# A change to a kernel

A Trainium2 kernel in Tile for eight cores. Each change is traced through the code before it is run; then its result is given, and at the end why.

## The inputs

From the reference program:

~~~python
kernel_name = 'mk_adaln_d1_jaxref_r8_d2fa8e'
~~~

The reference program's inputs, by name, type and shape, before any split over the cores:

~~~text
L0_attn_x: bfloat16 [2, 512, 256]
L0_attn_w_qkv: bfloat16 [256, 768]
L0_attn_w_o: bfloat16 [256, 256]
L0_attn_dw1: bfloat16 [256, 1, 4, 128]
L0_attn_qkw: bfloat16 [1, 4, 128, 4, 16]
L0_attn_dd_w: bfloat16 [256, 1, 64]
L0_ffn_router_w: bfloat16 [256, 8]
L0_ffn_gate_w: bfloat16 [8, 256, 256]
L0_ffn_up_w: bfloat16 [8, 256, 256]
L0_ffn_down_w: bfloat16 [8, 256, 256]
L0_ffn_shared_gate_w: bfloat16 [256, 256]
L0_ffn_shared_up_w: bfloat16 [256, 256]
L0_ffn_shared_down_w: bfloat16 [256, 256]
L0_c: bfloat16 [2, 256]
L0_wmod: bfloat16 [256, 1536]
~~~

## The kernel

This version passes the check below.

~~~python
import numpy as np
from concourse import mybir, bass
from concourse.libnrt import PhysicalAddress, get_dma_mask_from_physical, logical_to_physical_core_id
F32 = mybir.dt.float32
F16 = mybir.dt.float16
BF = mybir.dt.bfloat16
U32 = mybir.dt.uint32
ACTF = mybir.ActivationFunctionType
ALU = mybir.AluOpType
AX = mybir.AxisListType
POOL = mybir.EngineType.Pool
NODE = 128
def input_shard_spec():
    return {"L0_attn_x": ("core_a", ("core_b", "hbm"), None), "L0_c": ("core_a", None)}
def peers(arm):
    base = (arm.logical - arm.logical % 8) % NODE
    return arm.logical % 8, [
        logical_to_physical_core_id(base + r, arm.node_id_4, trn_type="TRN2") for r in range(8)
    ]
def send(src_phys, dst_phys, mask, src, dst, sem):
    legal = get_dma_mask_from_physical(src_phys, dst_phys)
    mask &= legal
    pa = PhysicalAddress.from_phys(dst_phys)
    return bass.RemoteDMATransfer(
        dma_engine_mask=mask, srcs=[src], dsts=[bass.Dst(dst, rid=pa.rid, pnc=pa.pnc, write_sem=sem)]
    )
def bc(ap, axis, n):
    u = ap.unsqueeze(axis)
    shape = list(u.shape)
    shape[axis] = n
    return u.to_broadcast(shape)
def kernel(tc, ins, outs):
    nc = tc.nc
    with (
        tc.sbuf_pool(name="sb", bufs=1) as sb,
        tc.sbuf_pool(name="wk", bufs=2) as wk,
        tc.sbuf_pool(name="wk4", bufs=4) as wk4,
        tc.psum_pool(name="ps", bufs=1) as ps,
    ):
        got = [
            sb.tile([128, 4, 768], F16, name="rq"),
            sb.tile([128, 4, 128], F16, name="rA"),
            sb.tile([128, 4, 128], F16, name="rB"),
            sb.tile([128, 4, 256], F16, name="ro"),
            sb.tile([128, 8, 256], BF, name="fin"),
        ]
        zz = sb.tile([128, 512], F16, name="zz")
        ones = sb.tile([128, 128], F32, name="ones")
        nc.gpsimd.memset(ones[:], 1.0)
        nc.vector.memset(got[4][:, 0:5, :], 0.0)
        nc.gpsimd.memset(got[4][:, 5:8, :], 0.0)
        nc.vector.memset(zz[:], 0.0)
        with tc.collective(replica_groups=[list(range(8))], shared_outs=[t[:] for t in got], sems=5) as cc:
            with tc.manual_schedule():
                body(tc, nc, cc, ins, outs, sb, wk, wk4, ps, got, zz, ones)
def body(tc, nc, cc, ins, outs, sb, wk, wk4, ps, got, zz, ones):
    pe, dve, act, pool, sp = nc.tensor, nc.vector, nc.scalar, nc.gpsimd, nc.sync
    rq, rA, rB, ro, fin = got
    x, c = ins["L0_attn_x"], ins["L0_c"]
    psL = lambda: ps.tile([128, 512], F32, tag="L", bufs=3, name="psL")
    psU = lambda: ps.tile([128, 512], F32, tag="U", bufs=2, name="psU")
    psO = lambda: ps.tile([128, 512], F32, tag="O", bufs=2, name="psO")
    psM = lambda: ps.tile([128, 512], F32, tag="M", bufs=1, name="psM")
    xt = sb.tile([128, 256], BF, name="xt")
    cT = sb.tile([128, 2], BF, name="cT")
    wmod = sb.tile([128, 2, 1536], BF, name="wmod")
    dw1 = sb.tile([128, 2, 512], BF, name="dw1")
    wqkv = sb.tile([128, 2, 768], BF, name="wqkv")
    qkw = sb.tile([128, 4, 64], BF, name="qkw")
    ddw = sb.tile([128, 2, 64], BF, name="ddw")
    wo = sb.tile([128, 2, 256], BF, name="wo")
    rw = sb.tile([128, 2, 8], BF, name="rw")
    wmv = ins["L0_wmod"][:, :].rearrange("(k p) f -> p k f", p=128)
    sp.dma_start(out=xt[:], in_=x[0])
    with nc.allow_non_contiguous_dma(reason="tiny"):
        act.dma_start(out=cT[:], in_=c[0].rearrange("(k p) -> p k", p=128))
    sp.dma_start(out=wmod[:, :, 0:512], in_=wmv[:, :, 0:512])
    act.dma_start(out=dw1[:], in_=ins["L0_attn_dw1"][:, :, :, :].rearrange("(k p) g c f -> p k (g c f)", p=128))
    sp.dma_start(out=wqkv[:], in_=ins["L0_attn_w_qkv"][:, :].rearrange("(k p) f -> p k f", p=128))
    with nc.allow_non_contiguous_dma(reason="small rows"):
        sp.dma_start(out=qkw[:], in_=ins["L0_attn_qkw"][0].rearrange("c k i n -> k c (i n)"))
        sp.dma_start(out=ddw[:], in_=ins["L0_attn_dd_w"][:, 0, :].rearrange("(k p) m -> p k m", p=128))
        sp.dma_start(out=rw[:], in_=ins["L0_ffn_router_w"][:, :].rearrange("(k p) f -> p k f", p=128))
    sp.dma_start(out=wo[:], in_=ins["L0_attn_w_o"][:, :].rearrange("(k p) f -> p k f", p=128))
    sp.dma_start(out=wmod[:, :, 512:1536], in_=wmv[:, :, 512:1536])
    def warm(n, cols=512):
        t = psM()
        for _ in range(n):
            pe.matmul(t[:, 0:cols], lhsT=zz[:, 0:128], rhs=zz[:, 0:cols], start=True, stop=True)
    warm(6)
    mhalf = sb.tile([128, 4], F32, name="mhalf")
    id32 = sb.tile([128, 128], F32, name="id32")
    idf = sb.tile([128, 128], F16, name="idf")
    idb = sb.tile([128, 128], BF, name="idb")
    cm = sb.tile([128, 128], BF, name="cm")
    iot = sb.tile([128, 8], F32, name="iot")
    onef = sb.tile([128, 128], F16, name="onef")
    scr = sb.tile([128, 1], F32, name="scr")
    Sel = sb.tile([128, 8, 128], F16, name="Sel")
    pool.memset(mhalf[:], -0.5)
    sel = dict(pattern=[[-1, 128]], base=0, channel_multiplier=1)
    pool.affine_select(out=id32[:], in_=ones[:], compare_op=ALU.is_equal, fill=0.0, **sel)
    act.activation(scr[:], ones[:, 0:1], ACTF.Gelu_apprx_tanh)
    pool.memset(cm[:], 0.0)
    pool.affine_select(out=cm[:], in_=cm[:], compare_op=ALU.is_ge, fill=-1.0e30, **sel)
    pool.iota(iot[:], pattern=[[1, 8]], base=0, channel_multiplier=0, allow_small_or_imprecise_dtypes=True)
    pool.memset(onef[:], 1.0)
    sq = sb.tile([128, 4, 2, 17], F32, name="sq")
    pool.memset(sq[:, :, :, 16:17], 16e-6)
    dve.tensor_copy(idf[:], id32[:])
    dve.tensor_copy(idb[:], id32[:])
    dve.tensor_copy(Sel[:].rearrange("p a (h n) -> p a h n", n=16), bc(idf[:].rearrange("p (a n) -> p a n", n=16), 2, 8))
    def ln_stats(src, nm):
        st = sb.tile([128, 6], F32, name=nm + "st")
        mv = sb.tile([128, 2], F32, name=nm + "mv")
        rs = sb.tile([128, 1], F32, name=nm + "rs")
        dve.bn_stats(st[:], src)
        dve.bn_aggr(mv[:], st[:])
        dve.tensor_scalar(rs[:], mv[:, 1:2], 1e-5, None, ALU.add)
        pool.tensor_tensor(rs[:], rs[:], mhalf[:, 0:1], ALU.pow)
        return mv, rs
    mv1, rs1 = ln_stats(xt[:], "a")
    th = sb.tile([128, 2], F32, name="th")
    ch = sb.tile([128, 2], F32, name="ch")
    s32 = sb.tile([128, 2], F32, name="s32")
    r1 = sb.tile([128, 2], F32, name="r1")
    sp3 = sb.tile([128, 2, 3], BF, name="sp3")
    act.activation(th[:], cT[:], ACTF.Tanh, scale=0.5)
    dve.tensor_scalar(ch[:], cT[:], 0.5, None, ALU.mult)
    dve.scalar_tensor_tensor(s32[:], th[:], 1.0, ch[:], ALU.add, ALU.mult)
    dve.tensor_copy(sp3[:, :, 0], s32[:])
    xn = sb.tile([128, 256], F32, name="xn")
    dve.tensor_sub(sp3[:, :, 1], s32[:], sp3[:, :, 0])
    dve.tensor_scalar(xn[:], xt[:], mv1[:, 0:1], rs1[:], ALU.subtract, ALU.mult)
    dve.tensor_sub(r1[:], s32[:], sp3[:, :, 0])
    dve.tensor_sub(sp3[:, :, 2], r1[:], sp3[:, :, 1])
    modc = sb.tile([128, 12], F32, name="modc")
    pm = psU()
    for blk in range(4):
        for k in range(2):
            pe.matmul(pm[:, blk * 2 : blk * 2 + 2], lhsT=wmod[:, k, blk * 128 : blk * 128 + 128], rhs=sp3[:, k, 0:2],
                      start=k == 0, stop=k == 1)
    ptk = [psL(), psL()]
    for k in range(2):
        pe.transpose(ptk[k][:, 0:128], xn[:, k * 128 : (k + 1) * 128], id32[:])
    dve.tensor_reduce(modc[:, 0:4], pm[:, 0:8].rearrange("p (a b) -> p a b", b=2), AX.X, ALU.add)
    dve.tensor_scalar(modc[:, 2:4], modc[:, 2:4], 1.0, None, ALU.add)
    sa, ca, sb2, cb = modc[:, 0:2], modc[:, 2:4], modc[:, 6:8], modc[:, 8:10]
    hT = sb.tile([128, 2, 128], F16, name="hT")
    act.activation(hT[:, 0, :], ptk[0][:, 0:128], ACTF.Identity, bias=sa[:, 0:1], scale=ca[:, 0:1])
    dve.tensor_scalar(hT[:, 1, :], ptk[1][:, 0:128], ca[:, 1:2], sa[:, 1:2], ALU.mult, ALU.add)
    warm(2)
    wqk = sb.tile([128, 2, 2, 256], BF, name="wqk")
    for a in range(2):
        for k in range(2):
            (pool, dve)[k].tensor_copy(wqk[:, k, a, :].rearrange("p (h n) -> p h n", n=16),
                                       wqkv[:, k, a * 256 : a * 256 + 256].rearrange("p (n h) -> p h n", h=16))
    dwh = sb.tile([128, 4, 128], F16, name="dwh")
    for a in range(2):
        pt = psL()
        for ci in range(2):
            c0 = (2 * a + ci) * 128
            for k in range(2):
                pe.matmul(pt[:, ci * 128 : (ci + 1) * 128], lhsT=dw1[:, k, c0 : c0 + 128], rhs=hT[:, k, :],
                          start=k == 0, stop=k == 1)
        act.activation(dwh[:, 2 * a : 2 * a + 2, :].rearrange("p a t -> p (a t)"), pt[:, 0:256], ACTF.Gelu_apprx_tanh)
    wd = [psU(), psU()]
    pdd = psO()
    for k in range(2):
        pe.matmul(pdd[:, 0:64], lhsT=hT[:, k, :], rhs=ddw[:, k, :], start=k == 0, stop=k == 1)
    pv = psL()
    for k in range(2):
        pe.matmul(pv[:, 0:256], lhsT=hT[:, k, :], rhs=wqkv[:, k, 512:768].rearrange("p (n h) -> p h n", h=16),
                  start=k == 0, stop=k == 1)
    for ci in range(4):
        pe.matmul(wd[ci // 2][:, ci % 2 * 64 : ci % 2 * 64 + 64], lhsT=dwh[:, ci, :], rhs=qkw[:, ci, :],
                  start=True, stop=True)
    pay = sb.tile([128, 768], F16, name="pay")
    pqk = [psL(), psL()]
    for which in range(2):
        for j in range(2):
            for k in range(2):
                pe.matmul(pqk[which][:, j * 128 : (j + 1) * 128], lhsT=wqk[:, k, which, 128 * j : 128 * j + 128],
                          rhs=hT[:, k, :], start=k == 0, stop=k == 1)
    warm(8)
    dd = sb.tile([128, 2, 2, 16], F32, name="dd")
    act.activation(dd[:].rearrange("p a b m -> p (a b m)"), pdd[:, 0:64], ACTF.Tanh)
    act.copy(pay[:, 512:768], pv[:, 0:256])
    act.activation(pay[:, 0:256], pqk[0][:, 0:256], ACTF.Copy, scale=0.25)
    act.copy(pay[:, 256:512], pqk[1][:, 0:256])
    def exchange(i, src, to=(0, 1, 2, 3)):
        for arm in tc.SwitchCoreId([POOL], n=4 * NODE):
            me, phys = peers(arm)
            gg, b = me % 4, me // 4
            cc.remote_dma_fused([
                send(phys[me], phys[b * 4 + j], 0xF << (4 * j), src(j), got[i][:, gg, :], cc.sems[i].sem)
                for j in to
            ])
    W = [w[:, 0:128].rearrange("p (c i n) -> p c i n", i=4, n=16) for w in wd]
    Am = sb.tile([128, 4, 2, 2, 64], F16, name="Am")
    ss = sb.tile([128, 4, 2], F32, name="ss")
    rr = sb.tile([128, 4, 2], F32, name="rr")
    w1 = sb.tile([128, 4, 2, 16], F32, name="w1")
    w2 = sb.tile([128, 4, 2, 16], F32, name="w2")
    pr = [[sb.tile([128, 2, 16, 16], F32, name=f"pr{a}{i}") for i in range(2)] for a in range(2)]
    tt = sb.tile([128, 2, 256], F32, name="tt")
    def rms(a):
        cs = slice(2 * a, 2 * a + 2)
        dve.tensor_copy(w1[:, cs], W[a][:, :, 0:2, :])
        dve.tensor_mul(sq[:, cs, :, 0:16], w1[:, cs], w1[:, cs])
        dve.tensor_reduce(ss[:, cs], sq[:, cs], AX.X, ALU.add)
        for i in (1, 0):
            pool.tensor_tensor(rr[:, cs, i], ss[:, cs, i], mhalf[:, 0:2], ALU.pow)
        dve.tensor_scalar(w2[:, cs], W[a][:, :, 2:4, :], 4.0, None, ALU.mult)
    def outer(a, i):
        cs = slice(2 * a, 2 * a + 2)
        u1, u2 = w1[:, cs, i, :], w2[:, cs, i, :]
        o_, i_ = (u2, u1) if a == 0 else (u1, u2)
        dve.tensor_mul(pr[a][i][:], bc(o_, 3, 16), bc(i_, 2, 16))
    def mix(a):
        for ci in range(2):
            act.activation(tt[:, ci, :], pr[a][1][:, ci].rearrange("p m n -> p (m n)"), ACTF.Copy,
                           scale=rr[:, 2 * a + ci, 1:2])
            dg = tt[:, ci, 0:256:17]
            pool.tensor_add(dg, dg, dd[:, a, ci])
            dve.scalar_tensor_tensor(Am[:, :, a, ci, :], pr[a][0][:, ci].rearrange("p (g m) n -> p g (m n)", g=4),
                                     rr[:, 2 * a + ci, 0:1], tt[:, ci, :].rearrange("p (g f) -> p g f", g=4),
                                     ALU.mult, ALU.add)
    exchange(0, lambda j: pay[:])
    rms(0)
    dve.tensor_scalar(dd[:, :, 0, :], dd[:, :, 0, :], 1.0, None, ALU.add)
    outer(0, 1)
    outer(0, 0)
    mix(0)
    AT = sb.tile([128, 4, 128], F16, name="AT")
    pa = [psL(), psL()]
    for j in range(4):
        pe.matmul(pa[j // 2][:, j % 2 * 128 : j % 2 * 128 + 128], lhsT=Am[:, j, 0].rearrange("p c f -> p (c f)"),
                  rhs=idf[:], start=True, stop=True)
    warm(10)
    act.copy(AT[:, 0:2].rearrange("p j t -> p (j t)"), pa[0][:, 0:256])
    act.activation(scr[:], ones[:, 0:1], ACTF.Exp)
    dve.tensor_copy(AT[:, 2:4].rearrange("p j t -> p (j t)"), pa[1][:, 0:256])
    exchange(1, lambda j: AT[:, j, :])
    rms(1)
    outer(1, 1)
    outer(1, 0)
    mix(1)
    exchange(2, lambda j: Am[:, j, 1].rearrange("p c f -> p (c f)"))
    cc.wait_inc(cc.sems[0], 16, acquire=[rq[:]])
    cc.wait_inc(cc.sems[1], 16, acquire=[rA[:]])
    qT = lambda r, j: rq[:, r, j * 128 : (j + 1) * 128]
    kT = lambda r, j: rq[:, r, 256 + j * 128 : 384 + j * 128]
    kT_ = lambda n, j: rq[:, 0:n, 256 + j * 128 : 384 + j * 128]
    vv = lambda r: rq[:, r, 512:768]
    kx = sb.tile([128, 2, 4, 512], F16, name="kx")
    qx = [sb.tile([128, 2, 4, 128], F16, name=f"qx{r}") for r in range(4)]
    vx = [sb.tile([128, 4, 256], F16, name=f"vx{r}") for r in range(4)]
    op = sb.tile([128, 4, 256], F16, name="op")
    ats = {}
    def selp(r, ci, ps_=psM, on_dve=False):
        pa = ps_()
        for m in range(4):
            pe.matmul(pa[:, m * 128 : (m + 1) * 128], lhsT=Sel[:, ci * 4 + m, :], rhs=rA[:, r, :],
                      start=True, stop=True)
        at = wk4.tile([128, 4, 128], F16, name="at")
        (dve.tensor_copy if on_dve else act.copy)(at[:].rearrange("p m t -> p (m t)"), pa[:])
        ats[r, ci] = at
    def mult(r, ci, eng1=dve):
        src, dst = ((qT, qx[r][:, :, :, :]), (kT, kx[:, :, :, r * 128 : (r + 1) * 128]))[ci]
        for j in range(2):
            (eng1 if j else dve).tensor_mul(dst[:, j], bc(src(r, j), 1, 4), ats[r, ci][:])
    def buildv(r, n, eng):
        eng.tensor_mul(
            vx[r][:, n, :].rearrange("p (h m) -> p h m", m=16),
            vv(r).rearrange("p (h m) -> p h m", m=16), bc(rB[:, r, 64 + n * 16 : 80 + n * 16], 1, 16))
    class Item:
        pass
    plan = [(0, (0, 1), 0), (1, (0, 1), 1), (1, (2, 3), 1)] + [(2, (n,), 2) for n in range(4)]
    plan += [(3, (n,), 3) for n in range(4)] + [(0, (2, 3), 4)]
    part0 = sb.tile([128, 256], F16, name="part0")
    items = []
    for i, (r, hs_, g) in enumerate(plan):
        t = Item()
        t.r, t.hs, t.g, t.na = r, hs_, g, len(hs_)
        t.ext, t.nb, t.w = (r + 1) * 128, r + 1, (r + 1) * 128 * len(hs_)
        t.first = i == 0 or plan[i - 1][2] != g
        t.last = i == len(plan) - 1 or plan[i + 1][2] != g
        items.append(t)
    def logits(t):
        t.pl = psL()
        for a, n in enumerate(t.hs):
            c0 = a * t.ext
            for j in range(2):
                pe.matmul(t.pl[:, c0 : c0 + t.ext], lhsT=qx[t.r][:, j, n, :], rhs=kT_(t.nb, j), start=j == 0, stop=False)
            for j in range(2):
                pe.matmul(t.pl[:, c0 : c0 + t.ext], lhsT=qT(t.r, j), rhs=kx[:, j, n, 0 : t.ext], start=False, stop=False)
            pe.matmul(t.pl[:, c0 + t.r * 128 : c0 + t.ext], lhsT=idb[:], rhs=cm[:], start=False, stop=True)
        t.ng = wk4.tile([128, 2], F32, name="ng")
        t.su = wk4.tile([128, 2], F32, name="su")
        t.P = wk4.tile([128, 512], F16, name="P")
    def rowmax(t):
        dve.tensor_reduce(t.ng[:, 0 : t.na], t.pl[:, 0 : t.w].rearrange("p (a s) -> p a s", a=t.na), AX.X, ALU.max,
                          negate=True)
    def expo(t):
        for a in range(t.na):
            cs = slice(a * t.ext, (a + 1) * t.ext)
            act.activation(t.P[:, cs], t.pl[:, cs], ACTF.Exp, bias=t.ng[:, a : a + 1], scale=1.0,
                           accum_out=t.su[:, a : a + 1])
    def diag(t):
        ri = wk4.tile([128, 2], F32, name="ri")
        dve.reciprocal(ri[:, 0 : t.na], t.su[:, 0 : t.na])
        t.dg = wk4.tile([128, 2, 128], F16, name="dg")
        pool.affine_select(out=t.dg[:, 0 : t.na, :], in_=bc(ri[:, 0 : t.na], 2, 128), compare_op=ALU.is_equal,
                           fill=0.0, pattern=[[0, t.na], [-1, 128]], base=0, channel_multiplier=1)
    def transp(t):
        pp = psM()
        for a in range(t.na):
            for b in range(t.nb):
                bs = slice(a * t.ext + b * 128, a * t.ext + (b + 1) * 128)
                pe.matmul(pp[:, bs], lhsT=t.P[:, bs], rhs=t.dg[:, a, :], start=True, stop=True)
        t.PT = wk4.tile([128, 512], F16, name="PT")
        act.copy(t.PT[:, 0 : t.w], pp[:, 0 : t.w])
    def pv_(t):
        t.pu = psU()
        t.o = psO()[:, 0:256] if t.first else items[items.index(t) - 1].o
        if t.g == 4:
            pe.matmul(t.o, lhsT=idf[:], rhs=part0[:], start=True, stop=False)
        for a, n in enumerate(t.hs):
            for b in range(t.nb):
                bs = slice(a * t.ext + b * 128, a * t.ext + (b + 1) * 128)
                pe.matmul(t.pu[:, a * 256 : a * 256 + 256], lhsT=t.PT[:, bs], rhs=vv(b), start=b == 0, stop=b == t.nb - 1)
                for j in range(2):
                    js = slice(j * 128, (j + 1) * 128)
                    pe.matmul(t.o[:, js], lhsT=vx[b][:, n, js], rhs=t.PT[:, bs],
                              start=t.first and a == 0 and b == 0 and j == 0 and t.g != 4, stop=False)
    def zmul(t):
        t.Z = wk4.tile([128, 2, 256], F16, name="Z")
        n0 = t.hs[0]
        dve.tensor_mul(
            t.Z[:, 0 : t.na, :].rearrange("p a (h m) -> p a h m", m=16),
            t.pu[:, 0 : t.na * 256].rearrange("p (a h m) -> p a h m", a=t.na, m=16),
            bc(rB[:, t.r, n0 * 16 : (n0 + t.na) * 16].rearrange("p (a m) -> p a m", m=16), 2, 16))
        t.zs = [t.Z[:, a, :] for a in range(t.na)]
        if not t.first:
            t.zs = items[items.index(t) - 1].zs + t.zs
        if not t.last and len(t.zs) == 2:
            zs = wk4.tile([128, 256], F16, name="zs")
            dve.tensor_add(zs[:], t.zs[0], t.zs[1])
            t.zs = [zs[:]]
    def zadd(t):
        if not t.last:
            return
        for i, z in enumerate(t.zs):
            for j in range(2):
                js = slice(j * 128, (j + 1) * 128)
                pe.matmul(t.o[:, js], lhsT=z[:, js], rhs=idf[:], start=False, stop=i == len(t.zs) - 1 and j == 1)
        act.copy(part0[:] if t.g == 0 else op[:, t.r, :], t.o)
    gate = sb.tile([128, 2, 2], F32, name="gate")
    gt = sb.tile([128, 2, 2], F32, name="gt")
    wor = sb.tile([128, 2, 256], F16, name="wor")
    woT = sb.tile([128, 2, 256], F16, name="woT")
    gab = sb.tile([128, 256], F32, name="gab")
    rgab = sb.tile([128, 256], F32, name="rgab")
    dgb = sb.tile([128, 2, 128], F16, name="dgb")
    dgr = sb.tile([128, 2, 128], F16, name="dgr")
    rgb = sb.tile([128, 2], F32, name="rgb")
    ga, gb = gate[:, 0, :], gate[:, 1, :]
    def side0():
        pm = psM()
        for blk in range(4, 12):
            for k in range(2):
                pe.matmul(pm[:, blk * 3 : blk * 3 + 3], lhsT=wmod[:, k, blk * 128 : blk * 128 + 128],
                          rhs=sp3[:, k, :], start=k == 0, stop=k == 1)
        dve.tensor_reduce(modc[:, 4:12], pm[:, 12:36].rearrange("p (a b) -> p a b", b=3), AX.X, ALU.add)
        dve.tensor_scalar(modc[:, 8:10], modc[:, 8:10], 1.0, None, ALU.add)
    def side1():
        raw = modc[:].rearrange("p (a b) -> p a b", a=2)[:, :, 4:6]
        pool.tensor_scalar(gt[:], raw, 0.0, 0.5, ALU.is_ge, ALU.mult)
        pool.tensor_scalar(gate[:], raw, 0.25, None, ALU.max)
        pool.tensor_tensor(gt[:], gt[:], gate[:], ALU.add)
        pool.tensor_scalar(gate[:], raw, -0.25, -0.25, ALU.min, ALU.add)
        pool.tensor_tensor(gate[:], gt[:], gate[:], ALU.add)
    def side2():
        dve.reciprocal(rgb[:], gb)
        for k in range(2):
            pool.tensor_scalar(wor[:, k, :].rearrange("p (h n) -> p h n", n=16),
                               wo[:, k, :].rearrange("p (n h) -> p h n", h=16), ga[:, k : k + 1], None, ALU.mult)
            pool.affine_select(out=dgb[:, k, :], in_=gb[:, k : k + 1].to_broadcast([128, 128]),
                               compare_op=ALU.is_equal, fill=0.0, **sel)
            pool.affine_select(out=dgr[:, k, :], in_=rgb[:, k : k + 1].to_broadcast([128, 128]),
                               compare_op=ALU.is_equal, fill=0.0, **sel)
    def side3():
        pw = psL()
        for j in range(2):
            for k in range(2):
                pe.matmul(pw[:, j * 256 + k * 128 : j * 256 + (k + 1) * 128], lhsT=wor[:, k, 128 * j : 128 * j + 128],
                          rhs=idf[:], start=True, stop=True)
        act.copy(woT[:].rearrange("p a b -> p (a b)"), pw[:])
    def side4():
        pg = psL()
        for k in range(2):
            pe.matmul(pg[:, k * 128 : (k + 1) * 128], lhsT=onef[:], rhs=dgb[:, k, :], start=True, stop=True)
        act.copy(gab[:], pg[:, 0:256])
        pr_ = psL()
        for k in range(2):
            pe.matmul(pr_[:, k * 128 : (k + 1) * 128], lhsT=onef[:], rhs=dgr[:, k, :], start=True, stop=True)
        act.copy(rgab[:], pr_[:, 0:256])
    def front(t):
        logits(t)
        rowmax(t)
        expo(t)
    vq = [(0, 0), (0, 1), (1, 0), (1, 1), (1, 2), (1, 3), (0, 2), (0, 3)] + [(r, n) for r in (2, 3) for n in range(4)]
    def vchunk(k):
        for _ in range(k):
            if vq:
                r, n = vq.pop(0)
                buildv(r, n, pool)
    I = items
    N = len(items)
    selp(0, 0, psL)
    selp(0, 1, on_dve=True)
    selp(1, 0, psL)
    selp(1, 1, psL)
    mult(0, 0)
    mult(0, 1, pool)
    logits(I[0])
    mult(1, 0)
    mult(1, 1, pool)
    cc.wait_inc(cc.sems[2], 16, acquire=[rB[:]])
    rowmax(I[0])
    expo(I[0])
    logits(I[1])
    selp(2, 0, psU)
    selp(2, 1, psO)
    vchunk(2)
    diag(I[0])
    rowmax(I[1])
    transp(I[0])
    mult(2, 0)
    expo(I[1])
    logits(I[2])
    mult(2, 1)
    vchunk(2)
    pv_(I[0])
    rowmax(I[2])
    diag(I[1])
    expo(I[2])
    logits(I[3])
    transp(I[1])
    zmul(I[0])
    rowmax(I[3])
    vchunk(2)
    diag(I[2])
    expo(I[3])
    extra = {
        1: [lambda: selp(3, 0)],
        2: [lambda: mult(3, 0), lambda: selp(3, 1)],
        3: [lambda: mult(3, 1)],
        4: [side0],
        5: [side1],
        6: [side2],
        9: [side3],
        10: [side4],
    }
    wgu = sb.tile([128, 9, 2, 2, 256], BF, name="wgu")
    wdn = sb.tile([128, 9, 2, 256], BF, name="wdn")
    pool.tensor_copy(wgu[0:1, :, :, :, 0], rA[0:1, 0, 0:36].rearrange("p (a b c) -> p a b c", a=9, b=2))
    pool.tensor_copy(wdn[0:1, :, :, 0], rA[0:1, 0, 0:18].rearrange("p (a b) -> p a b", a=9))
    for j, nm in enumerate(("gate", "up")):
        for k in range(2):
            sp.dma_start(
                out=wgu[:, 0:8, k, j, :],
                in_=ins[f"L0_ffn_{nm}_w"][:, k * 128 : (k + 1) * 128, :].rearrange("e p f -> p e f"),
            )
        sp.dma_start(
            out=wgu[:, 8, :, j, :], in_=ins[f"L0_ffn_shared_{nm}_w"][:, :].rearrange("(k p) f -> p k f", p=128)
        )
    for k in range(2):
        sp.dma_start(
            out=wdn[:, 0:8, k, :],
            in_=ins["L0_ffn_down_w"][:, k * 128 : (k + 1) * 128, :].rearrange("e p f -> p e f"),
        )
    sp.dma_start(out=wdn[:, 8, :, :], in_=ins["L0_ffn_shared_down_w"][:, :].rearrange("(k p) f -> p k f", p=128))
    for i in range(1, N):
        t = I[i]
        if i + 2 < N:
            diag(I[i + 2])
        vchunk(2)
        if i >= 2:
            zmul(I[i - 1])
        if i + 3 < N:
            logits(I[i + 3])
            rowmax(I[i + 3])
        if i + 1 < N:
            transp(I[i + 1])
        if i + 3 < N:
            expo(I[i + 3])
        pv_(t)
        zadd(I[i - 1])
        for f in extra.get(i, []):
            f()
    exchange(3, lambda j: op[:, j, :], (1, 2, 3))
    zmul(items[-1])
    zadd(items[-1])
    exchange(3, lambda j: op[:, j, :], (0,))
    cc.wait_inc(cc.sems[3], 16, acquire=[ro[:]])
    py = psU()
    pe.matmul(py[:, 0:256], lhsT=idb[:], rhs=xt[:], start=True, stop=False)
    warm(4)
    for s_ in range(4):
        for j in range(2):
            pe.matmul(py[:, 0:256], lhsT=ro[:, s_, j * 128 : (j + 1) * 128], rhs=woT[:, j, :], start=False,
                      stop=s_ == 3 and j == 1)
    warm(2)
    x2 = sb.tile([128, 256], F32, name="x2")
    x2g = sb.tile([128, 256], F16, name="x2g")
    xn2 = sb.tile([128, 256], F16, name="xn2")
    mv2, rs2 = ln_stats(py[:, 0:256], "b")
    act.copy(x2[:], py[:, 0:256])
    dve.tensor_scalar(xn2[:], x2[:], mv2[:, 0:1], rs2[:], ALU.subtract, ALU.mult)
    h2T = sb.tile([128, 2, 128], F16, name="h2T")
    ptk = [psL(), psL()]
    for k in range(2):
        pe.matmul(ptk[k][:, 0:128], lhsT=xn2[:, k * 128 : (k + 1) * 128], rhs=idf[:], start=True, stop=True)
    act.activation(h2T[:, 0, :], ptk[0][:, 0:128], ACTF.Identity, bias=sb2[:, 0:1], scale=cb[:, 0:1])
    dve.tensor_scalar(h2T[:, 1, :], ptk[1][:, 0:128], cb[:, 1:2], sb2[:, 1:2], ALU.mult, ALU.add)
    warm(1)
    plg = psL()
    for k in range(2):
        pe.matmul(plg[:, 0:8], lhsT=h2T[:, k, :], rhs=rw[:, k, :], start=k == 0, stop=k == 1)
    psh = psO()
    for k in range(2):
        pe.matmul(psh[:], lhsT=h2T[:, k, :], rhs=wgu[:, 8, k].rearrange("p a b -> p (a b)"), start=k == 0, stop=k == 1)
    warm(1)
    lg = sb.tile([128, 8], F32, name="lg")
    mx = sb.tile([128, 8], F32, name="mx")
    ix = sb.tile([128, 8], U32, name="ix")
    ixf = sb.tile([128, 1], F32, name="ixf")
    oh = sb.tile([128, 8], F16, name="oh")
    sc = sb.tile([128, 1], F32, name="sc")
    hs = sb.tile([128, 2], F32, name="hs")
    dve.tensor_copy(lg[:], plg[:, 0:8])
    dve.max(mx[:], lg[:])
    act.activation(sc[:], mx[:, 0:1], ACTF.Tanh, scale=0.5)
    dve.max_index(ix[:], mx[:], lg[:])
    dve.tensor_copy(ixf[:], ix[:, 0:1])
    dve.tensor_scalar(oh[:], iot[:], ixf[:], None, ALU.is_equal)
    mb = sb.tile([128, 8, 128], F16, name="mb")
    hxe = sb.tile([128, 8, 2, 128], F16, name="hxe")
    pmk = [psL(), psL(), psM(), psO()]
    for q in range(4):
        for e in range(2):
            pe.matmul(pmk[q][:, e * 128 : (e + 1) * 128],
                      lhsT=oh[:, 2 * q + e : 2 * q + e + 1].to_broadcast([128, 128]), rhs=idf[:], start=True, stop=True)
    tsh = sb.tile([128, 256], F32, name="tsh")
    hsh = sb.tile([128, 256], F16, name="hsh")
    for q in range(4):
        es = slice(2 * q, 2 * q + 2)
        act.copy(mb[:, es, :].rearrange("p e t -> p (e t)"), pmk[q][:, 0:256])
        for k in range(2):
            dve.tensor_mul(hxe[:, es, k, :], bc(h2T[:, k, :], 1, 2), mb[:, es, :])
    act.activation(tsh[:], psh[:, 0:256], ACTF.Tanh, scale=0.5)
    dve.tensor_scalar(hs[:, 0:1], sc[:], 0.25, 0.25, ALU.mult, ALU.add)
    dve.scalar_tensor_tensor(hs[:, 1:2], hs[:, 0:1], 2.0, hs[:, 0:1], ALU.mult, ALU.mult)
    dve.scalar_tensor_tensor(tsh[:], tsh[:], 1.0, psh[:, 0:256], ALU.add, ALU.mult)
    dve.scalar_tensor_tensor(hsh[:], tsh[:], 0.5, psh[:, 256:512], ALU.mult, ALU.mult)
    dve.tensor_mul(x2g[:], x2[:], rgab[:])
    def ffn_in(pt, j, es):
        for e in es:
            for k in range(2):
                pe.matmul(pt[:, 0:256], lhsT=hxe[:, e, k, :], rhs=wgu[:, e, k, j, :],
                          start=e == 0 and k == 0, stop=e == 7 and k == 1)
    pgt, pup = psU(), psU()
    ffn_in(pgt, 0, range(8))
    tse = sb.tile([128, 256], F32, name="tse")
    gse = sb.tile([128, 256], F32, name="gse")
    hse = sb.tile([128, 256], F16, name="hse")
    seT = sb.tile([128, 2, 128], F16, name="seT")
    act.activation(tse[:], pgt[:, 0:256], ACTF.Tanh, scale=hs[:, 0:1])
    dve.tensor_scalar(gse[:], pgt[:, 0:256], hs[:, 1:2], None, ALU.mult)
    dve.scalar_tensor_tensor(gse[:], tse[:], 1.0, gse[:], ALU.add, ALU.mult)
    shT = sb.tile([128, 2, 128], F16, name="shT")
    pht = psL()
    for k in range(2):
        pe.matmul(pht[:, k * 128 : (k + 1) * 128], lhsT=hsh[:, k * 128 : (k + 1) * 128], rhs=idf[:], start=True, stop=True)
    act.copy(shT[:].rearrange("p a b -> p (a b)"), pht[:, 0:256])
    ffn_in(pup, 1, range(8))
    pf = psO()
    pe.matmul(pf[:, 0:256], lhsT=idf[:], rhs=x2g[:], start=True, stop=False)
    for k in range(2):
        pe.matmul(pf[:, 0:256], lhsT=shT[:, k, :], rhs=wdn[:, 8, k, :], start=False, stop=False)
    ptk = [psL(), psL()]
    for k in range(2):
        ks = slice(k * 128, (k + 1) * 128)
        dve.tensor_mul(hse[:, ks], gse[:, ks], pup[:, ks])
        pe.matmul(ptk[k][:, 0:128], lhsT=hse[:, ks], rhs=idf[:], start=True, stop=True)
        act.copy(seT[:, k, :], ptk[k][:, 0:128])
    warm(1)
    hxd = sb.tile([128, 2, 8, 128], F16, name="hxd")
    for k in range(2):
        for es in (slice(0, 4), slice(4, 8)):
            dve.tensor_mul(hxd[:, k, es, :], bc(seT[:, k, :], 1, 4), mb[:, es, :])
    for k in range(2):
        for e in range(8):
            pe.matmul(pf[:, 0:256], lhsT=hxd[:, k, e, :], rhs=wdn[:, e, k, :], start=False, stop=e == 7 and k == 1)
    y = sb.tile([128, 256], BF, name="y")
    dve.tensor_mul(y[:], pf[:, 0:256], gab[:])
    for arm in tc.SwitchCoreId([POOL], n=4 * NODE):
        me, phys = peers(arm)
        cc.remote_dma_fused([send(phys[me], phys[0], 0xFFFF, y[:], fin[:, me, :], cc.sems[4].sem)])
        if me == 0:
            cc.wait_inc(cc.sems[4], 96, acquire=[fin[:]])
    sp.dma_start(out=outs[0][:, :, :].flatten_outer_dims().rearrange("(r p) d -> p r d", p=128), in_=fin[:])
~~~

## The check

Each version is built for the chip and then run in the instruction-level simulator with its race detector on. The run must end, and the outputs must be finite and agree with the reference within bounds. A version can fail by a data race, a semaphore race, a deadlock, NaN or inf, wrong values, a read of memory that it has not written, or a refusal by the build. The simulator fills memory that was never written with NaN and refuses most reads of bytes that still belong to an earlier tile. Tile gives a tile its slot at its first write; tiles of one tag take their slots in the order in which the code first writes them, while other ready work may be reordered; a deadlock over slots is found when the kernel is built.

## Change 1, to the kernel above

~~~diff
--- before.py
+++ after.py
@@ -203,35 +203,44 @@
     w1 = sb.tile([128, 4, 2, 16], F32, name="w1")
     w2 = sb.tile([128, 4, 2, 16], F32, name="w2")
     pr = [[sb.tile([128, 2, 16, 16], F32, name=f"pr{a}{i}") for i in range(2)] for a in range(2)]
-    tt = sb.tile([128, 2, 256], F32, name="tt")
+    tt = [sb.tile([128, 2, 256], F32, name=f"tt{a}") for a in range(2)]
     def rms(a):
         cs = slice(2 * a, 2 * a + 2)
         dve.tensor_copy(w1[:, cs], W[a][:, :, 0:2, :])
         dve.tensor_mul(sq[:, cs, :, 0:16], w1[:, cs], w1[:, cs])
         dve.tensor_reduce(ss[:, cs], sq[:, cs], AX.X, ALU.add)
+        dve.tensor_scalar(w2[:, cs], W[a][:, :, 2:4, :], 4.0, None, ALU.mult)
+    def rpow(a):
+        cs = slice(2 * a, 2 * a + 2)
         for i in (1, 0):
             pool.tensor_tensor(rr[:, cs, i], ss[:, cs, i], mhalf[:, 0:2], ALU.pow)
-        dve.tensor_scalar(w2[:, cs], W[a][:, :, 2:4, :], 4.0, None, ALU.mult)
     def outer(a, i):
         cs = slice(2 * a, 2 * a + 2)
         u1, u2 = w1[:, cs, i, :], w2[:, cs, i, :]
         o_, i_ = (u2, u1) if a == 0 else (u1, u2)
         dve.tensor_mul(pr[a][i][:], bc(o_, 3, 16), bc(i_, 2, 16))
-    def mix(a):
+    def mix1(a):
         for ci in range(2):
-            act.activation(tt[:, ci, :], pr[a][1][:, ci].rearrange("p m n -> p (m n)"), ACTF.Copy,
+            act.activation(tt[a][:, ci, :], pr[a][1][:, ci].rearrange("p m n -> p (m n)"), ACTF.Copy,
                            scale=rr[:, 2 * a + ci, 1:2])
-            dg = tt[:, ci, 0:256:17]
+            dg = tt[a][:, ci, 0:256:17]
             pool.tensor_add(dg, dg, dd[:, a, ci])
+    def mix0(a):
+        for ci in range(2):
             dve.scalar_tensor_tensor(Am[:, :, a, ci, :], pr[a][0][:, ci].rearrange("p (g m) n -> p g (m n)", g=4),
-                                     rr[:, 2 * a + ci, 0:1], tt[:, ci, :].rearrange("p (g f) -> p g f", g=4),
+                                     rr[:, 2 * a + ci, 0:1], tt[a][:, ci, :].rearrange("p (g f) -> p g f", g=4),
                                      ALU.mult, ALU.add)
     exchange(0, lambda j: pay[:])
     rms(0)
+    rpow(0)
     dve.tensor_scalar(dd[:, :, 0, :], dd[:, :, 0, :], 1.0, None, ALU.add)
     outer(0, 1)
     outer(0, 0)
-    mix(0)
+    mix1(0)
+    rms(1)
+    rpow(1)
+    mix0(0)
+    outer(1, 1)
     AT = sb.tile([128, 4, 128], F16, name="AT")
     pa = [psL(), psL()]
     for j in range(4):
@@ -239,13 +248,12 @@
                   rhs=idf[:], start=True, stop=True)
     warm(10)
     act.copy(AT[:, 0:2].rearrange("p j t -> p (j t)"), pa[0][:, 0:256])
-    act.activation(scr[:], ones[:, 0:1], ACTF.Exp)
     dve.tensor_copy(AT[:, 2:4].rearrange("p j t -> p (j t)"), pa[1][:, 0:256])
     exchange(1, lambda j: AT[:, j, :])
-    rms(1)
-    outer(1, 1)
     outer(1, 0)
-    mix(1)
+    mix1(1)
+    act.activation(scr[:], ones[:, 0:1], ACTF.Exp)
+    mix0(1)
     exchange(2, lambda j: Am[:, j, 1].rearrange("p c f -> p (c f)"))
     cc.wait_inc(cc.sems[0], 16, acquire=[rq[:]])
     cc.wait_inc(cc.sems[1], 16, acquire=[rA[:]])
@@ -274,6 +282,22 @@
         eng.tensor_mul(
             vx[r][:, n, :].rearrange("p (h m) -> p h m", m=16),
             vv(r).rearrange("p (h m) -> p h m", m=16), bc(rB[:, r, 64 + n * 16 : 80 + n * 16], 1, 16))
+    def selh(r, ci, h, ps_, on_dve=False):
+        pa = ps_()
+        for m in range(2):
+            pe.matmul(pa[:, m * 128 : (m + 1) * 128], lhsT=Sel[:, ci * 4 + 2 * h + m, :], rhs=rA[:, r, :],
+                      start=True, stop=True)
+        at = sb.tile([128, 2, 128], F16, tag="ah", bufs=4, name="ah")
+        (dve.tensor_copy if on_dve else act.copy)(at[:].rearrange("p m t -> p (m t)"), pa[:, 0:256])
+        ats[r, ci, h] = at
+    def multh(r, ci, h, split=False):
+        hs = slice(2 * h, 2 * h + 2)
+        dst = (qx[r][:, :, hs, :], kx[:, :, hs, r * 128 : (r + 1) * 128])[ci]
+        src = rq[:, r, ci * 256 : ci * 256 + 256].rearrange("p (j t) -> p j t", j=2)
+        at = ats[r, ci, h]
+        for eng, js in ((dve, slice(0, 1)), (pool, slice(1, 2))) if split else ((dve, slice(0, 2)),):
+            n = js.stop - js.start
+            eng.tensor_mul(dst[:, js], bc(src[:, js], 2, 2), bc(at[:], 1, n))
     class Item:
         pass
     plan = [(0, (0, 1), 0), (1, (0, 1), 1), (1, (2, 3), 1)] + [(2, (n,), 2) for n in range(4)]
@@ -418,33 +442,39 @@
                 buildv(r, n, pool)
     I = items
     N = len(items)
-    selp(0, 0, psL)
-    selp(0, 1, on_dve=True)
-    selp(1, 0, psL)
-    selp(1, 1, psL)
-    mult(0, 0)
-    mult(0, 1, pool)
+    selh(0, 0, 0, psU)
+    selh(0, 1, 0, psO, on_dve=True)
+    selh(1, 0, 0, psU)
+    selh(1, 1, 0, psO)
+    multh(0, 0, 0)
+    multh(0, 1, 0, True)
     logits(I[0])
-    mult(1, 0)
-    mult(1, 1, pool)
+    multh(1, 0, 0)
+    selh(0, 1, 1, psM)
+    rowmax(I[0])
+    multh(1, 1, 0, True)
+    expo(I[0])
+    selh(1, 0, 1, psU)
+    logits(I[1])
+    selh(1, 1, 1, psO)
     cc.wait_inc(cc.sems[2], 16, acquire=[rB[:]])
-    rowmax(I[0])
-    expo(I[0])
-    logits(I[1])
-    selp(2, 0, psU)
-    selp(2, 1, psO)
     vchunk(2)
     diag(I[0])
+    multh(0, 1, 1)
+    multh(1, 0, 1)
     rowmax(I[1])
     transp(I[0])
+    expo(I[1])
+    multh(1, 1, 1)
+    selp(2, 0, psU)
+    selp(2, 1, psO, on_dve=True)
+    logits(I[2])
     mult(2, 0)
-    expo(I[1])
-    logits(I[2])
+    pv_(I[0])
+    vchunk(2)
+    diag(I[1])
+    rowmax(I[2])
     mult(2, 1)
-    vchunk(2)
-    pv_(I[0])
-    rowmax(I[2])
-    diag(I[1])
     expo(I[2])
     logits(I[3])
     transp(I[1])
@@ -459,7 +489,8 @@
         3: [lambda: mult(3, 1)],
         4: [side0],
         5: [side1],
-        6: [side2],
+        6: [side2, lambda: selh(0, 0, 1, psM)],
+        7: [lambda: multh(0, 0, 1)],
         9: [side3],
         10: [side4],
     }
~~~

### Trace

1. The diff, hunk by hunk.
 - `tt` becomes two SBUF tiles `tt0` and `tt1`, [128,2,256] F32 each.
 - `rms` loses its two Pool powers, which become `rpow`. The `w2` write stays on DVE in `rms`.
 - `mix` splits into `mix1` (ACT scale, Pool diagonal add) and `mix0` (DVE combine into `Am`).
 - Call order: `rms(1)`, `rpow(1)` and `outer(1, 1)` move ahead of the `AT` transposes; the dummy Exp moves after `mix1(1)`.
 - New `selh` and `multh`: half-size selection and multiply, with SBUF tag `ah` of 4 bufs and PSUM tags U, O, M.
 - The prologue is reordered: `selp`/`mult` for r = 0, 1 become halves, and `cc.wait_inc(cc.sems[2], ...)` comes later.
 - `extra` gains `selh(0, 0, 1, psM)` at 6 and `multh(0, 0, 1)` at 7.

2. `tt`, `rr`, `w1`, `w2`. Does each read follow its write? `rms(0)` writes `w1[:,0:2]`, `ss[:,0:2]`, `w2[:,0:2]`; `rpow(0)` writes `rr[:,0:2]`; `outer` writes `pr[0]`; `mix1(0)` reads `pr[0][1]` and `rr[...,1:2]` and writes `tt[0]`; `mix0(0)` reads `pr[0][0]`, `rr[...,0:1]`, `tt[0]`. For a = 1: `rms(1)`, `rpow(1)`, `outer(1,1)`, `outer(1,0)`, `mix1(1)`, `mix0(1)`. `pr[1][1]` exists before `mix1(1)` and `pr[1][0]` before `mix0(1)`. The +1.0 on `dd[:, :, 0, :]` covers both a values and still precedes `mix1(0)`. No name `mix` or bare `tt` use remains.

3. Does interleaving a = 1 into a = 0 overwrite anything? Slices 0:2 and 2:4 of `w1`, `w2`, `sq`, `ss`, `rr` are disjoint, and `tt` is now per a. `sq` column 16 comes from the earlier memset, which covers all four rows. `Am[:, :, 0]` is what the `AT` matmuls read; `mix0(1)` writes `Am[:, :, 1]`. Exchange 2 is still emitted after `mix0(1)`. The moved Exp only writes `scr`.

4. `selh` coverage. Eight calls: (0,0,0), (0,1,0), (1,0,0), (1,1,0), (0,1,1), (1,0,1), (1,1,1), (0,0,1). The selector index `ci*4 + 2*h + m` gives 0..1, 4..5 for h = 0 and 2..3, 6..7 for h = 1, which are the four m values of old `selp`. PSUM columns 0:256 are written and `pa[:, 0:256]` is copied, so no unwritten column is read.

5. `multh` shapes. For ci = 0, `dst` is `qx[r][:, :, hs, :]`, [128,2,2,128]. `src` is `rq[:, r, 0:256]` as [128,2,128], and `bc(src[:, js], 2, 2)` is [128,n,2,128]. `bc(at[:], 1, n)` is [128,n,2,128]. For ci = 1 the source starts at 256, matching `kT`, and dst is `kx[:, :, hs, r*128:...]`. With `split`, DVE takes j = 0 and Pool j = 1. All operands are SBUF F16 starting at partition 0, so Pool touches no PSUM and DVE has no quadrant mismatch. Each has three free dims.

6. Do the logits meet written data?
 - I[0]: r = 0, n 0..1: needs `qx[0]` h0 and `kx` h0 columns 0:128, from (0,0,0) and (0,1,0), both before.
 - I[1]: r = 1, n 0..1: (1,0,0) and (1,1,0) precede `logits(I[1])`.
 - I[2]: r = 1, n 2..3: `qx[1]` h1 from (1,0,1), `kx` h1 columns 0:256 from (0,1,1) and (1,1,1). All three are emitted before `logits(I[2])`.
 - I[3]: r = 2, n = 0: `mult(2, 0)` and `mult(2, 1)` precede `logits(I[3])`; `kx` columns 0:256 at n = 0 are present.
 - I[7], r = 3, is emitted at i = 4; `mult(3, 1)` is at i = 3.
 - I[11]: r = 0, n 2..3: emitted at i = 8. `qx[0]` h1 comes from `multh(0, 0, 1)` at i = 7, after its `selh` at i = 6; `kx` h1 is (0,1,1). This closes on the last trip.

7. `ah` slots, 4 bufs. First four writes take slots 0..3. (0,1,1) takes slot 0, last read by `multh(0,0,0)`, emitted earlier. (1,0,1) takes slot 1 after `multh(0,1,0)`; (1,1,1) takes slot 2 after `multh(1,0,0)`; (0,0,1) takes slot 3 after `multh(1,1,0)`. Each release precedes the reuse in code.

8. PSUM slots: can an engine block on itself? U: pm, wd0, wd1, (0,0,0), (1,0,0), (1,0,1), `selp(2,0)`, pu of I[0]. The first selh needs wd0, last read by `rms(0)`; the second needs wd1, last read by `rms(1)`. (1,0,1) needs the ACT copy of (0,0,0). pu needs the copy of (1,0,1). O: pdd, (0,1,0), (1,1,0), (1,1,1), `selp(2,1)`, then `t.o` of I[0], which needs the (1,1,1) copy. `t.o` of I[1] takes `selp(2,1)`'s slot, freed by its DVE copy. M: warm, (0,1,1), `transp(I[0])`; the copy of (0,1,1) is emitted before. At i = 6 the M tile of (0,0,1) is copied by ACT before `transp` at i = 7.

9. Cross-engine cycle, prologue.
 - PE: four selh, logits I0, selh 011, 101, logits I1, selh 111, transp I0, selp 20, 21, logits I2, pv I0.
 - ACT: copies 000, 100, 110, 011, expo I0, copies 101, 111, PT copy of I0, expo I1, copy 20.
 - DVE: copy 010, mults, rowmax I0, mult 110, reciprocal I0, mults 011 and 101, rowmax I1, mult 111, copy 21, mult 20, reciprocal I1, rowmax I2.
 - Pool: halves of 010 and 110, vx chunk, affine I0.
 Is any wait backward? logits I1 needs mult 110, which follows rowmax I0, which needs only logits I0. The reciprocal needs expo I0, which needs rowmax I0. PT copy needs transp I0, which needs Pool's affine and PE work up to selh 111; selh 111 needs the copy of 010. Copy 111 sits before the PT copy on ACT. rowmax I1 needs logits I1. No edge points backward.

10. The moved `sems[2]` wait. First rB readers are `vchunk(2)` right after it and then `zmul(I[0])`; `selh` and `multh` read only rA and rq, acquired on sems 0 and 1. The count stays 16, and exchange 2 still precedes it on every core. Semaphore values are untouched.

11. `vx` for `pv_`: the first `vchunk(2)` gives (0,0), (0,1) before `pv_(I[0])`; the second gives (1,0), (1,1) before `pv_(I[1])`; the third and the i = 1 chunk give (1,2), (1,3), (0,2), (0,3) before `pv_(I[2])`. The emitted number of chunks is unchanged.

12. Space: `tt` adds 2048 bytes and `ah` 4 × 512 = 2048 bytes per partition. The large tiles (`wgu` 18432, `wdn` 9216, `kx`, `qx`, `vx` 8192 each) plus the rest come to roughly 155 KiB, against about 208 KiB usable by the Trainium skill's page on SBUF.

13. PSUM engine clashes: ACT and DVE copies of selh tiles that are live at the same time use different banks, since each live tile has its own; a later tile that takes a used bank needs the earlier tile's copy first. The Trainium skill's PSUM page makes same-bank access by two engines an error; here readers of one tile follow its matmuls through tile dependencies.

14. Weighing: no fault found. The riskiest new access is I[11]'s read of `qx[0]` h1, closed by `7: [lambda: multh(0, 0, 1)]` one trip before `logits(I[11])`. The tightest ordering, slots in U, O and M, closes in steps 8 and 9. The forecast is a pass.

Verdict before the run: it passes the check (chance of passing: 88 in 100).

### Result

The version passed the check.

## Why change 1 passed

A near version read memory that it had not written, or went out of bounds:

~~~text
concourse.bass_interp.WorkerFailure: Worker process crashed during simulation: 1 (exit code 1), 2 (exit code 1), 3 (exit code 1), 4 (exit code 1), 5 (exit code 1), 6 (exit code 1), 7 (exit code 1), 8 (exit code 1)
Worker 1 raised RuntimeError: Attempt to read data for sbuf tensor qx0_1872 (id: 60) accessed memory that's uninitialized
(The other workers' errors are in this exception's `raised`, and on stderr.)
~~~

From that version to this one:

~~~diff
--- before.py
+++ after.py
@@ -490,7 +490,6 @@
         4: [side0],
         5: [side1],
-        6: [side2],
-        7: [lambda: selh(0, 0, 1, psM)],
-        8: [lambda: multh(0, 0, 1)],
+        6: [side2, lambda: selh(0, 0, 1, psM)],
+        7: [lambda: multh(0, 0, 1)],
         9: [side3],
         10: [side4],
~~~

The change fills only heads 0 and 1 of `qx[0]` in the prologue and leaves heads 2 and 3, `qx[0][:, :, 2:4, :]`, to `extra`. Their only reader is the last item, `(0, (2, 3), 4)`, which is I[11] of N = 12. The loop runs `logits(I[i + 3])` at i = 8, before that trip's `for f in extra.get(i, [])` at the bottom. So the write has to be emitted by the end of trip 7. `7: [lambda: multh(0, 0, 1)]` does that, with its `ah` tile made by `selh(0, 0, 1, psM)` at trip 6.

The near version placed the same pair one trip later, at 7 and 8. There `logits(I[11])` came before `multh(0, 0, 1)` inside trip 8. Tile tracks dependencies in the order the code is written, so the matmuls had no earlier writer to wait for, and the simulator stopped with `sbuf tensor qx0_1872` "accessed memory that's uninitialized". That is the tensor named `qx0`, and the differing lines are exactly these `extra` entries. The deciding rule comes from the code's emission order; the message confirms it.

The key half, `kx[:, :, 2:4, 0:128]`, is safe in both versions: `multh(0, 1, 1)` stands in the prologue.

The trace in hindsight. The forecast was right. Step 6 decided it: emitted at i = 8, written at i = 7, the exact margin the near version lost. Step 14 rightly named it the riskiest access.

The instructions in step 9's four engine lists stand in code order; its Pool halves 010 and 110 are `multh(0, 1, 0, True)` and `multh(1, 1, 0, True)`. Step 12's 8192 for `qx` and for `vx` is each set of four 2048-byte tiles. Its "roughly 155 KiB" is not summed there, but the printed tiles with their `bufs` do add up to about that. 

The pass settles the slot doubts at the build and the uninitialized-read doubts in the simulator; the chip was not run.

To carry over. When a write is deferred into a software-pipelined loop, compare its trip and its place within the trip with the look-ahead reader's: here `logits` runs three items ahead and before `extra`, so the write must be emitted a trip earlier.
